# A change to a kernel

A Trainium2 kernel in Tile for eight cores. Each change is traced through the code before it is run; then its result is given, and at the end why.

## The inputs

From the reference program:

~~~python
kernel_name = 'mk_macaron_d1_jaxref_r8_fd63cd'
_drawn_inputs = setup_float32
def setup_float32(seed: int=0):
    np.random.seed(seed)
    _w = jnp.asarray
    def _L0_attn_setup():
        import jax, jax.numpy as jnp
        import numpy as np
        B, N, D = (2, 256, 128)
        H, FD, HD = (16, 16, 64)
        ENC = 64
        EPS = 1e-12
        RD = 4.0
        RRD = 2.0
        R2 = float(np.sqrt(2.0))
        def taylor_exp(x):
            x2 = (x[..., :, None] * x[..., None, :]).reshape(*x.shape[:-1], FD * FD) / R2
            return jnp.concatenate([jnp.ones_like(x[..., :1]), x / RRD, x2 / RD], axis=-1)
        key = jax.random.key(0)
        ks = jax.random.split(key, 7)
        s = 1.0 / np.sqrt(D)
        x = jax.random.normal(ks[0], (B, N, D), dtype=jnp.float32)
        Wq = jax.random.normal(ks[1], (H * FD, D), dtype=jnp.float32) * s
        Wk = jax.random.normal(ks[2], (H * FD, D), dtype=jnp.float32) * s
        Wv = jax.random.normal(ks[3], (H * HD, D), dtype=jnp.float32) * s
        Wk_enc = jax.random.normal(ks[4], (H * FD, D), dtype=jnp.float32) * s
        Wv_enc = jax.random.normal(ks[5], (H * HD, D), dtype=jnp.float32) * s
        Wout = jax.random.normal(ks[6], (D, H * HD), dtype=jnp.float32) * s
        return {'x': x, 'Wq': Wq, 'Wk': Wk, 'Wv': Wv, 'Wk_enc': Wk_enc, 'Wv_enc': Wv_enc, 'Wout': Wout}
    _L0_attn_in = _L0_attn_setup()
    def _L0_ffn_setup():
        import jax, jax.numpy as jnp
        import numpy as np
        from math import ceil
        CAPACITY_FACTOR = 2.0
        MIN_CAPACITY = 4
        key = jax.random.key(0)
        ks = jax.random.split(key, 4)
        B, S, D, Di, E = (4, 256, 128, 512, 8)
        x = jax.random.normal(ks[0], (B, S, D), dtype=jnp.float32)
        Wr = jax.random.normal(ks[1], (D, E), dtype=jnp.float32) * D ** (-0.5)
        W1 = jax.random.normal(ks[2], (E, D, Di), dtype=jnp.float32) * D ** (-0.5)
        b1 = jnp.zeros((E, Di), dtype=jnp.float32)
        W2 = jax.random.normal(ks[3], (E, Di, D), dtype=jnp.float32) * Di ** (-0.5)
        b2 = jnp.zeros((E, D), dtype=jnp.float32)
        return {'x': x, 'Wr': Wr, 'W1': W1, 'b1': b1, 'W2': W2, 'b2': b2}
    _L0_ffn_in = _L0_ffn_setup()
    _d = {'L0_attn_x': _L0_attn_in['x'], 'L0_attn_Wq': _L0_attn_in['Wq'], 'L0_attn_Wk': _L0_attn_in['Wk'], 'L0_attn_Wv': _L0_attn_in['Wv'], 'L0_attn_Wk_enc': _L0_attn_in['Wk_enc'], 'L0_attn_Wv_enc': _L0_attn_in['Wv_enc'], 'L0_attn_Wout': _L0_attn_in['Wout'], 'L0_ffn_Wr': _L0_ffn_in['Wr'], 'L0_ffn_W1': _L0_ffn_in['W1'], 'L0_ffn_b1': _L0_ffn_in['b1'], 'L0_ffn_W2': _L0_ffn_in['W2'], 'L0_ffn_b2': _L0_ffn_in['b2']}
    _x0 = _d['L0_attn_x']
    _d['L0_attn_x'] = jax.random.normal(jax.random.fold_in(jax.random.key(0), 1), (16, 256, 128), dtype=_x0.dtype)
    del _x0
    return _d
def setup_float32(seed=0):
    import zlib
    import numpy as np
    out = dict(_drawn_inputs(seed))
    spreads = {'L0_ffn_b1': (0.0, 0.1), 'L0_ffn_b2': (0.0, 0.1)}
    factors = {}
    for name, (base, spread) in spreads.items():
        noise = np.random.default_rng([zlib.crc32(name.encode()), seed]).standard_normal(out[name].shape)
        drawn = base * np.exp(spread * noise) if base else spread * noise
        out[name] = jnp.asarray(drawn.astype(out[name].dtype))
    for name, factor in factors.items():
        out[name] = (out[name] * factor).astype(out[name].dtype)
    return out
def setup_inputs():
    return {k: jnp.asarray(v).astype(jnp.bfloat16) for k, v in setup_float32(0).items()}
~~~

## The kernel

This version passes the check below.

~~~python
from contextlib import nullcontext
import numpy as np
import ml_dtypes
import concourse.bass as bass
from concourse import mybir
from concourse.libnrt import ArmIdentity, PhysicalAddress, get_dma_mask_from_physical
F32 = mybir.dt.float32
BF16 = mybir.dt.bfloat16
F16 = mybir.dt.float16
ACTF = mybir.ActivationFunctionType
ALU = mybir.AluOpType
AX = mybir.AxisListType
GROUPS = [list(range(8))]
NT = 16
ROUNDS = 5
HP = 400
CAP = 1024
def input_shard_spec():
    return {"L0_attn_x": (("core_a", "core_b", "hbm"), None, None)}
def _consts():
    bf = ml_dtypes.bfloat16
    p = np.arange(128)
    t = p % NT
    dif = np.eye(128)
    dif[127, :] -= 1.0
    cb = np.concatenate([np.eye(128), dif], 1).astype(np.float32).astype(bf)
    offs = [(t + 1) / 17.0 ** (r + 1) for r in range(ROUNDS)] + [0.0 * t]
    selt = (t[:, None] == np.arange(NT + 1)[None, :])
    upd = np.zeros((128, ROUNDS, NT + 1))
    for r in range(ROUNDS):
        upd[:, r, :NT] = -(17.0 ** -(r + 1))
        upd[:, r, NT] = NT * 17.0 ** -(r + 1) + offs[r + 1] - (offs[r] if r else 0.0)
    msk = np.stack([(p // 16) % 2 == 0, (p // 16) % 2 == 1], 1)
    cf = np.concatenate([np.eye(128), offs[0][:, None], msk, selt, upd.reshape(128, -1)], 1).astype(np.float32)
    return cb, cf
class Pump:
    def __init__(self):
        self.q = []
    def add(self, gen):
        self.q.append([gen, 0])
    def slot(self):
        for it in list(self.q):
            if it[1] > 0:
                it[1] -= 1
                continue
            try:
                n = next(it[0])
                it[1] = (n or 1) - 1
            except StopIteration:
                self.q.remove(it)
    def drain(self):
        while self.q:
            for it in self.q:
                it[1] = 0
            self.slot()
def kernel(tc, ins, outs):
    nc = tc.nc
    x_in = ins["L0_attn_x"]
    out = outs[0]
    V, S, G, T = nc.vector, nc.scalar, nc.gpsimd, nc.tensor
    with tc.sbuf_pool(name="cst", bufs=1) as cp, tc.sbuf_pool(name="wk", bufs=2) as wp, \
            tc.psum_pool(name="ps", bufs=2) as pp:
        def px_t(dt=F32, name="px"):
            return pp.tile([128, 512], dt, name=name, tag="px", bufs=2)
        def one(dt=F32, name="one"):
            return pp.tile([128, 512 if dt == F32 else 1024], dt, name=name, tag="one", bufs=2)
        def big(name="big"):
            return pp.tile([128, 512], F32, name=name, tag="big", bufs=3)
        def aux(dt=F32, name="aux"):
            return pp.tile([128, 512 if dt == F32 else 1024], dt, name=name, tag="aux", bufs=1)
        cb_, cf_ = _consts()
        xb = cp.tile([128, 4, 128], BF16, name="xb")
        nc.sync.dma_start(out=xb[:], in_=x_in[:, :, :].rearrange("b (c p) d -> p (b c) d", p=128))
        cb = cp.tile([128, 256], BF16, name="cb")
        S.dma_start(out=cb[:], in_=nc.inline_tensor(cb_, name="c_b")[:, :])
        wr = cp.tile([128, 8], BF16, name="wr")
        S.dma_start(out=wr[:], in_=ins["L0_ffn_Wr"][:, :])
        S.preload_act_table_set("gelu_and_others")
        cf = cp.tile(list(cf_.shape), F32, name="cf")
        nc.sync.dma_start(out=cf[:], in_=nc.inline_tensor(cf_, name="c_f")[:, :])
        w1 = cp.tile([128, 8, 512], BF16, name="w1")
        w1p = cp.tile([128, 8, 512], BF16, name="w1p")
        w2 = cp.tile([128, 8, 4, 128], BF16, name="w2")
        w1r = cp.tile([128, 6, 512], BF16, name="w1r")
        w1rs = ins["L0_ffn_W1"][:, 127:128, :].rearrange("e d h -> d e h").to_broadcast([128, 8, 512])
        w1s = ins["L0_ffn_W1"][:, :, :].rearrange("e d h -> d e h")
        w2s = ins["L0_ffn_W2"][:, :, :].rearrange("e (p c) d -> p e c d", c=4)
        nc.sync.dma_start(out=w1[:, 0:2], in_=w1s[:, 0:2])
        nc.sync.dma_start(out=w1p[127:128, :, :], in_=ins["L0_ffn_b1"][:, :])
        nc.sync.dma_start(out=w1[:, 2:4], in_=w1s[:, 2:4])
        nc.sync.dma_start(out=w2[:, 0:2], in_=w2s[:, 0:2])
        nc.sync.dma_start(out=w1r[:, 0:2], in_=w1rs[:, 2:4])
        nc.sync.dma_start(out=w1[:, 4:8], in_=w1s[:, 4:8])
        nc.sync.dma_start(out=w2[:, 2:4], in_=w2s[:, 2:4])
        nc.sync.dma_start(out=w1r[:, 2:6], in_=w1rs[:, 4:8])
        nc.sync.dma_start(out=w2[:, 4:8], in_=w2s[:, 4:8])
        identb, dif = cb[:, 0:128], cb[:, 128:256]
        identf = cf[:, 0:128]
        thr0 = cf[:, 128:129]
        mska = cf[:, 129:131]
        NU = ROUNDS * (NT + 1)
        warm = cp.tile([128, 512], BF16, name="warm")
        V.memset(warm[:], 1.0)
        nhalf = cp.tile([128, 4], F32, name="nhalf")
        V.memset(nhalf[:], -0.5)
        nones = cp.tile([128, 128], F32, name="nones")
        V.memset(nones[:], -1.0 / 128)
        hib = {}
        for f in (1, 2):
            for b in range(2):
                h = cp.tile([128, 2, 128], BF16, name="hi%d%d" % (f, b))
                G.memset(h[:, :, 127:128], 1.0)
                hib[f, b] = h
        gbp = [cp.tile([128, 128], BF16, name="gbp%d" % f) for f in range(2)]
        for f in range(2):
            G.memset(gbp[f][:], 0.0)
        def prep_w1(e, eng):
            p = px_t(name="pw")
            T.matmul(p[:], lhsT=dif, rhs=w1[:, e, :], start=True, stop=True)
            if eng is S:
                S.copy(w1p[0:127, e, :], p[0:127, :])
            else:
                V.tensor_copy(w1p[0:127, e, :], p[0:127, :])
        def sub_w1(e, ne):
            V.tensor_tensor(w1p[0:127, e:e + ne, :], w1[0:127, e:e + ne, :], w1r[0:127, e - 2:e - 2 + ne, :], ALU.subtract)
        def eng_last(eng):
            return [i for i in nc.cur_bb.bb.instructions if i.engine == eng][-1]
        def dve_last():
            return [i for i in nc.cur_bb.bb.instructions if i.engine == mybir.EngineType.DVE][-1]
        last = {}
        def stats(x, nm, b):
            st = wp.tile([128, 2, 6], F32, name=nm + "st", tag="st", bufs=2)
            mv = wp.tile([128, 2, 2], F32, name=nm + "mv", tag="mv", bufs=4)
            for k in range(2):
                V.bn_stats(st[:, k, :], x[:, 2 * b + k, :])
            for k in range(2):
                V.bn_aggr(mv[:, k, :], st[:, k, :])
            ve = wp.tile([128, 2], F32, name=nm + "ve", tag="ve", bufs=2)
            V.tensor_scalar(ve[:], mv[:, :, 1], 1e-5, None, ALU.add)
            rs = wp.tile([128, 2], F32, name=nm + "rs", tag="rs", bufs=4)
            last["pow"] = G.tensor_tensor(rs[:], ve[:], nhalf[:, 0:2], ALU.pow).ins
            return mv, rs
        def hi_of(x, nm, b, mv, rs, eng=None):
            hi = hib[1 if nm == "f1" else 2, b]
            for k in range(2):
                (eng or V).tensor_scalar(hi[:, k, 0:127], x[:, 2 * b + k, 0:127], mv[:, k, 0:1], rs[:, k:k + 1], ALU.subtract, ALU.mult)
            return hi
        def hi_T(hi, hiT, b):
            pt = one(BF16, name="pt")
            for k in range(2):
                T.transpose(pt[:, k * 128:(k + 1) * 128], hi[:, k, :], identb)
            V.tensor_copy(hiT[:, b * 256:(b + 1) * 256], pt[:, 0:256])
        def xhat1(x, nm, b, mv, rs, hiT):
            hi_T(hi_of(x, nm, b, mv, rs), hiT, b)
        wrc = cp.tile([128, 8], F32, name="wrc")
        def scores(nm, pl, b0, nb, rss, sc, scr):
            raw = pl.rearrange("p (b e) -> p b e", e=8)
            mx = wp.tile([128, nb], F32, name=nm + "mx", tag="mx", bufs=2)
            V.tensor_reduce(mx[:], raw, AX.X, ALU.max)
            lg = wp.tile([128, nb, 8], F32, name=nm + "lg", tag="lg", bufs=2)
            V.tensor_tensor(lg[:], raw, mx[:, :, None].to_broadcast([128, nb, 8]), ALU.subtract)
            for j, rs in enumerate(rss):
                V.tensor_tensor(lg[:, 2 * j:2 * j + 2], lg[:, 2 * j:2 * j + 2], rs[:, :, None].to_broadcast([128, 2, 8]), ALU.mult)
            th = wp.tile([128, nb, 8], F32, name=nm + "th", tag="th", bufs=2)
            S.activation(th[:], lg[:], ACTF.Tanh, scale=-0.5)
            V.tensor_scalar(th[:], th[:], 1.0, None, ALU.add)
            V.reciprocal(th[:], th[:])
            V.tensor_scalar(th[:], th[:], 2.0, -1.0, ALU.mult, ALU.add)
            sm = wp.tile([128, nb], F32, name=nm + "sm", tag="sm", bufs=2)
            V.tensor_reduce(sm[:], th[:], AX.X, ALU.add)
            V.reciprocal(sm[:], sm[:])
            for j in range(nb // 2):
                V.tensor_tensor(scr[:, b0 + 2 * j:b0 + 2 * j + 2], th[:, 2 * j:2 * j + 2, :, None].to_broadcast([128, 2, 8, NT]),
                                sm[:, 2 * j:2 * j + 2, None, None].to_broadcast([128, 2, 8, NT]), ALU.mult)
            V.tensor_tensor(sc[:, b0:b0 + nb, :], th[:],
                            sm[:, :, None].to_broadcast([128, nb, 8]), ALU.mult)
        def keyrep(nm, scr, kb, b):
            kT = one(name="kT")
            for k in range(2):
                T.transpose(kT[:, k * 128:(k + 1) * 128], scr[:, 2 * b + k].rearrange("p e t -> p (e t)"), identf)
            (S.copy if nm == "f2" and b == 0 else V.tensor_copy)(kb[:, b * 256:(b + 1) * 256], kT[:, 0:256])
        def pool_last():
            return [i for i in nc.cur_bb.bb.instructions if i.engine == mybir.EngineType.Pool][-1]
        def search(nm, sc, kb, gates, wait1, wait2):
            fi = 0 if nm == "f1" else 1
            if nm == "f1":
                yield 2
                with tc.issue_after([i for i in nc.cur_bb.bb.instructions if i.engine == mybir.EngineType.PE][-1]):
                    keyrep("f1", scr, kb1, 0)
                    keyrep("f1", scr, kb1, 1)
            vals = cp.tile([128, 512], F32, name=nm + "vals")
            with tc.collective(replica_groups=GROUPS, shared_outs=[vals[:]], sems=1) as cc:
                inc = cc.remote_dma_broadcast_einops(vals[:], kb[:], remote_sem=cc.sems[0],
                                                     rearrange="R (S t) n -> S (R t) n")
                cc.wait_inc(cc.sems[0], inc, acquire=[vals[:]])
            if nm == "f1":
                late_dmas()
            yield wait1
            upd = upds[fi]
            thr = thr0
            def count(thr):
                junk = wp.tile([128, 512], BF16, name=nm + "junk", tag="junk")
                cnt = wp.tile([128, 1], F16, name=nm + "cnt", tag="cnt")
                cnt_ins[0] = V.tensor_scalar(junk[:], vals[:], thr, None, ALU.is_ge, ALU.add, accum_out=cnt[:])
                return cnt
            cnt_ins = [None]
            n0 = len(nc.cur_bb.bb.instructions)
            with tc.issue_after(last["evac"]):
                cnt = count(thr)
            last["hold"] = [i for i in nc.cur_bb.bb.instructions[n0:] if i.engine == mybir.EngineType.DVE][0]
            if True:
                for r in range(ROUNDS):
                    pc = aux(name="pc")
                    yield 2 if r or nm == "f1" else 1
                    with tc.issue_after(eng_last(mybir.EngineType.PE)):
                        T.matmul(pc[:, 0:NT + 1], lhsT=cnt[:, 0:1].to_broadcast([128, 128]), rhs=selt[:], start=True, stop=True)
                    if r:
                        V.tensor_tensor(upd[:, r, NT:NT + 1], thr, upd[:, r, NT:NT + 1], ALU.add)
                    jk = wp.tile([128, NT + 1], F32, name=nm + "jk", tag="jk")
                    thrt = wp.tile([128, 1], F32, name=nm + "thr", tag="thr", bufs=3)
                    V.scalar_tensor_tensor(jk[:], pc[:, 0:NT + 1], CAP - 0.5, upd[:, r, :], ALU.is_lt, ALU.mult, accum_out=thrt[:])
                    thr = thrt[:, 0:1]
                    if r + 1 < ROUNDS:
                        cnt = count(thr)
            lov = thrt
            trecv = wp.tile([128, 8, 1], F32, name=nm + "trecv", tag="trecv")
            with tc.collective(replica_groups=GROUPS, shared_outs=[trecv[:]], sems=1) as cc:
                inc = cc.remote_dma_broadcast_einops(trecv[:], lov[:], remote_sem=cc.sems[0],
                                                     repeat="R p f -> S p R f")
                cc.wait_inc(cc.sems[0], inc, acquire=[trecv[:]])
            yield wait2
            yield from hp(gating(nm, fi, trecv, sc, gates))
        def gating(nm, fi, trecv, sc, gates):
            g = wp.tile([128, 4, 8], F32, name=nm + "g", tag="g")
            with tc.issue_after(last["evac"]):
                V.tensor_tensor(g[:], sc[:], trecv[:].rearrange("p r f -> p f r").to_broadcast([128, 4, 8]), ALU.is_ge)
            gf = wp.tile([128, 4, 8], F32, name=nm + "gf", tag="gf")
            V.scalar_tensor_tensor(gf[:], g[:], 0.5, sc[:], ALU.mult, ALU.mult)
            gb = gbp[fi]
            last["hold"] = V.tensor_copy(gb[:, 0:32], gf[:].rearrange("p b e -> p (b e)")).ins
            yield 1
            pg = aux(BF16, name="pg")
            with tc.issue_after(eng_last(mybir.EngineType.PE)):
                T.transpose(pg[:, 0:128], gb[:], identb)
            last["pehold"] = eng_last(mybir.EngineType.PE)
            gates["gf"] = gf
            for b in range(2 if nm == "f2" else 1):
                dg = wp.tile([128, 16, 128], BF16, name=nm + "dg", tag="dg%d" % b, bufs=1)
                gv = gf[:, 2 * b:2 * b + 2, :].rearrange("p k e -> p (k e)")
                nv, na = (0, 8) if b else (8, 0)
                if nm == "f1":
                    nv = 7
                G.affine_select(dg[:, nv:16 - na, :], gv[:, nv:16 - na, None].to_broadcast([128, 16 - nv - na, 128]), [[0, 16 - nv - na], [1, 128]],
                                ALU.is_equal, 0.0, base=0, channel_multiplier=-1)
                for j in range(16 - na, 16):
                    S.activation(dg[:, j, :], identb, ACTF.Copy, scale=gv[:, j:j + 1])
                for j in range(nv):
                    V.tensor_scalar(dg[:, j, :], identb, gv[:, j:j + 1], None, ALU.mult)
                    if b == 0 and j == (6 if nm == 'f1' else 2):
                        gT = wp.tile([128, 128], BF16, name=nm + "gT", tag="gT")
                        V.tensor_copy(gT[:], pg[:, 0:128])
                        gates["gT"] = gT
                yield 2
                gates["dg%d" % b] = dg
        def hp(gen):
            while True:
                with tc.high_priority(offset=HP):
                    try:
                        n = next(gen)
                    except StopIteration:
                        return
                yield n
        def combine(nm, b, gates, xes, x, x_out):
            while "dg%d" % b not in gates or len(xes[b]) < 8:
                yield 1
            pa = (aux if b else one)(name="pa")
            T.matmul(pa[:, 0:256], lhsT=gates["gT"][:], rhs=b2bd[:, b * 256:(b + 1) * 256],
                     start=True, stop=False, skip_group_check=True)
            dg = gates["dg%d" % b]
            for e in range(8):
                for k in range(2):
                    T.matmul(pa[:, k * 128:(k + 1) * 128], lhsT=dg[:, k * 8 + e, :], rhs=xes[b][e][:, k * 128:(k + 1) * 128],
                             start=False, stop=e == 7, skip_group_check=True)
            last["pehold"] = eng_last(mybir.EngineType.PE)
            last["hold"] = V.tensor_tensor(x_out[:, 2 * b:2 * b + 2, :].rearrange("p b d -> p (b d)"), pa[:, 0:256],
                                           x[:, 2 * b:2 * b + 2, :].rearrange("p b d -> p (b d)"), ALU.add).ins
        units = [(b, e) for b in range(2) for e in range(8)]
        def ffn_main(nm, hiT, xes, pump, hook=None):
            ph = {}
            hs = {}
            def w1m(u):
                b, e = units[u]
                if hook:
                    hook(u)
                h = wp.tile([128, 4, 256], BF16, name=nm + "h", tag="h", bufs=3)
                hold = last.pop("pehold", None)
                for cc in range(2):
                    p = big()
                    for c in range(2):
                        with tc.issue_after(hold) if hold is not None else nullcontext():
                          T.matmul(p[:, c * 256:(c + 1) * 256], lhsT=w1p[:, e, 2 * cc + c::4], rhs=hiT[:, b * 256:(b + 1) * 256],
                                 start=True, stop=True)
                    S.activation(h[:, 2 * cc:2 * cc + 2].rearrange("p c t -> p (c t)"), p[:], ACTF.Gelu)
                hs[u] = h
            w1m(0)
            for u in range(16):
                b, e = units[u]
                if u + 1 < 16:
                    w1m(u + 1)
                pump.slot()
                h = hs.pop(u)
                px = px_t()
                for k in range(2):
                    for c in range(4):
                        T.matmul(px[:, k * 128:(k + 1) * 128], lhsT=h[:, c, k * 128:(k + 1) * 128], rhs=w2[:, e, c, :],
                                 start=(c == 0), stop=(c == 3))
                with tc.issue_after(last["hold"]) if last.get("hold") is not None else nullcontext():
                    if nm == "f1" and b and "x1" in gates1:
                        acc1(e, px)
                        xes[b].append(None)
                    else:
                        xe = wp.tile([128, 256], BF16, name=nm + "xe", tag="xe", bufs=16)
                        if nm == "f2" and u in (3, 5, 7):
                            S.copy(xe[:], px[:, 0:256])
                        else:
                            last["evac"] = V.tensor_copy(xe[:], px[:, 0:256]).ins
                        xes[b].append(xe)
                last["hold"] = None
                pump.slot()
        def zero(t, sl=None):
            ap = t[:].bitcast(F32)
            G.memset(ap, 0.0)
        b2bd = cp.tile([128, 512], BF16, name="b2bd")
        zero(b2bd)
        wqn = cp.tile([128, 2, 128], BF16, name="wqn")
        wkn = cp.tile([128, 2, 128], BF16, name="wkn")
        wken = cp.tile([128, 2, 128], BF16, name="wken")
        wvn = cp.tile([128, 8, 128], BF16, name="wvn")
        wven = cp.tile([128, 8, 128], BF16, name="wven")
        won = cp.tile([128, 8, 128], BF16, name="won")
        for tl, k in ((wqn, "Wq"), (wkn, "Wk"), (wken, "Wk_enc")):
            nc.sync.dma_start(out=tl[:], in_=ins["L0_attn_" + k][:, :].rearrange("(p c) d -> p c d", c=2))
        def late_dmas():
            with tc.issue_after(pool_last()):
                G.memset(wven[0:1, 0, 0:2], 0.0)
                zero(qpt[1])
                for e in every:
                    G.memset(e[:].rearrange("p r d -> p (r d)").bitcast(F32), 0.0)
            first = nc.sync.dma_start(out=wven[:], in_=ins["L0_attn_Wv_enc"][:, :].rearrange("(p c) d -> p c d", c=8)).ins
            with tc.issue_after(first):
                nc.sync.dma_start(out=wvn[:], in_=ins["L0_attn_Wv"][:, :].rearrange("(p c) d -> p c d", c=8))
                nc.sync.dma_start(out=won[:], in_=ins["L0_attn_Wout"][:, :].rearrange("d (c h) -> d c h", c=8))
                for b in range(4):
                    nc.sync.dma_start(out=b2bd[8 * b:8 * b + 8, b * 128:(b + 1) * 128], in_=ins["L0_ffn_b2"][:, :])
        every = [cp.tile([128, 8, 256], BF16, name="every%d" % b) for b in range(2)]
        vt = cp.tile([128, 4, 16, 65], BF16, name="vt")
        vbdt = cp.tile([128, 2080], BF16, name="vbd")
        vbd = vbdt[:].rearrange("p (b r s e) -> p b r s e", b=2, r=8, s=2)
        G.memset(vt[:, :, :, 64:65], 1.0)
        zero(vbdt)
        for s in range(2):
            G.memset(vbd[64 * s:64 * s + 64, :, :, s, 64:65], 1.0)
        x1 = cp.tile([128, 4, 128], F32, name="x1")
        x2 = cp.tile([128, 4, 128], F32, name="x2")
        x3 = cp.tile([128, 4, 128], BF16, name="x3")
        hiT1 = cp.tile([128, 512], BF16, name="hiT1")
        hiT2 = cp.tile([128, 512], BF16, name="hiT2")
        xT = cp.tile([128, 512], F32, name="xT")
        xTb = cp.tile([128, 512], BF16, name="xTb")
        wr3 = cp.tile([128, 3, 8], BF16, name="wr3")
        wrt = cp.tile([128, 8], F32, name="wrt")
        sc1 = cp.tile([128, 4, 8], F32, name="sc1")
        sc2 = cp.tile([128, 4, 8], F32, name="sc2")
        kb1 = cp.tile([128, 512], F32, name="kb1")
        scr = cp.tile([128, 4, 8, NT], F32, name="scr")
        kb2 = cp.tile([128, 512], F32, name="kb2")
        selt = cp.tile([128, NT + 1], F16, name="selt")
        upds = [cp.tile([128, ROUNDS, NT + 1], F32, name="upd%d" % f) for f in range(2)]
        wrf = cp.tile([128, 8], F32, name="wrf")
        def dummy(n):
            for _ in range(n):
                T.matmul(pwm[:, 0:512], lhsT=warm[:, 0:128], rhs=warm[:], start=True, stop=True)
        pwm = big(name="pwm")
        with tc.manual_schedule(engines={mybir.EngineType.PE, mybir.EngineType.DVE, mybir.EngineType.Activation}):
            dummy(6)
            st0 = stats(xb, "f1", 0)
            pt = one(BF16, name="ptx")
            for b in range(4):
                T.transpose(pt[:, b * 128:(b + 1) * 128], xb[:, b, :], identb)
            S.copy(xTb[:], pt[:, 0:512])
            V.tensor_copy(wrf[:], wr[:])
            st1 = stats(xb, "f1", 1)
            ps = one(name="pse")
            T.matmul(ps[:, 0:8], lhsT=nones[:], rhs=wrf[:], start=True, stop=True)
            prep_w1(0, S)
            V.tensor_tensor(wrc[:], ps[:, 0:8], wrf[:], ALU.add)
            V.tensor_copy(wr3[:, 0, :], wrc[:])
            V.tensor_tensor(wrt[:], wrc[:], wr3[:, 0, :], ALU.subtract)
            hi0 = hi_of(xb, "f1", 0, *st0)
            V.tensor_copy(wr3[:, 1, :], wrt[:])
            V.tensor_tensor(wr3[:, 2, :], wrt[:], wr3[:, 1, :], ALU.subtract)
            dummy(1)
            hi_T(hi0, hiT1, 0)
            pl = px_t(name="pl")
            for b in range(4):
                for j in range(3):
                    T.matmul(pl[:, b * 8:(b + 1) * 8], lhsT=xTb[:, b * 128:(b + 1) * 128], rhs=wr3[:, j, :], start=j == 0, stop=j == 2)
            prep_w1(1, S)
        with tc.issue_after(last["pow"]):
            G.tensor_copy(selt[:], cf[:, 131:132 + NT])
            for u in upds:
                G.tensor_copy(u[:].rearrange("p r j -> p (r j)"), cf[:, 132 + NT:132 + NT + NU])
        with tc.high_priority():
            scores("f1", pl[:, 0:32], 0, 4, [st0[1], st1[1]], sc1, scr)
        xhat1(xb, "f1", 1, *st1, hiT1)
        wqT = cp.tile([128, 256], BF16, name="wqT")
        wkT = cp.tile([128, 256], BF16, name="wkT")
        wkeT = cp.tile([128, 256], BF16, name="wkeT")
        wvT = cp.tile([128, 1024], BF16, name="wvT")
        wveT = cp.tile([128, 1024], BF16, name="wveT")
        woT = cp.tile([128, 8, 128], BF16, name="woT")
        def weights():
            yield 11
            for src, dst, n in ((wqn, wqT, 2), (wkn, wkT, 2), (wken, wkeT, 2), (wvn, wvT, 8), (wven, wveT, 8), (won, None, 8)):
                p = one(BF16, name="pwt")
                for j in range(n):
                    T.transpose(p[:, j * 128:(j + 1) * 128], src[:, j, :], identb)
                pv = p[:, 0:n * 128].rearrange("d (c p) -> d c p", c=n)
                if dst is None:
                    S.copy(woT[:], pv)
                else:
                    S.copy(dst[:].rearrange("d (p c) -> d c p", c=n), pv)
                yield 2
        q3 = cp.tile([128, 2, 2, 3, 256], BF16, name="q3")
        qpt = [cp.tile([128, 6144], BF16, name="qpad%d" % b) for b in range(2)]
        qpad = [q[:].rearrange("p (g i s n) -> p g i s n", g=2, i=4, s=3) for q in qpt]
        with tc.issue_after(last["pow"]):
            zero(qpt[0])
        kT_ = cp.tile([128, 2, 2, 256], BF16, name="kT_")
        kez = cp.tile([128, 2, 2, 2, 64], BF16, name="kez")
        xaT = cp.tile([128, 512], BF16, name="xaT")
        x1p = cp.tile([128, 4, 128], F32, name="x1p")
        def attn_in(b):
            mv, rs = stats(x1, "at", b)
            yield 2
            xa = wp.tile([128, 2, 128], BF16, name="xa", tag="hi", bufs=2)
            for k in range(2):
                V.tensor_scalar(xa[:, k, :], x1[:, 2 * b + k, :], mv[:, k, 0:1], rs[:, k:k + 1], ALU.subtract, ALU.mult)
            yield 1
            pt = one(BF16, name="pt")
            for k in range(2):
                T.transpose(pt[:, k * 128:(k + 1) * 128], xa[:, k, :], identb)
            xt = xaT[:, b * 256:(b + 1) * 256]
            V.tensor_copy(xt, pt[:, 0:256])
            xt2 = wp.tile([128, 2, 64], BF16, name="xt2", tag="xt2", bufs=2)
            V.tensor_copy(xt2[:], pt[:, None, 0:64].to_broadcast([128, 2, 64]))
            yield 1
            p = one(name="pq")
            for g in range(2):
                T.matmul(p[:, g * 256:(g + 1) * 256], lhsT=wqT[:, g * 128:(g + 1) * 128], rhs=xt, start=True, stop=True)
            S.copy(q3[:, b, :, 2, :], p[:].rearrange("p (g n) -> p g n", g=2))
            p = one(name="pke")
            for g in range(2):
                T.matmul(p[:, g * 64:(g + 1) * 64], lhsT=wkeT[:, g * 128:(g + 1) * 128], rhs=xt[:, 0:64], start=True, stop=True)
            for s in range(2):
                S.activation(kez[:, b, :, s, :], p[:, 0:128].rearrange("p (g n) -> p g n", g=2), ACTF.Copy, scale=mska[:, s:s + 1])
            yield 1
            for s in range(2):
                V.tensor_scalar(q3[:, b, :, s, :], q3[:, b, :, 2, :], mska[:, s:s + 1], None, ALU.mult)
            for i in range(4):
                sl = slice(32 * i, 32 * i + 32)
                if b == 0 and i < 2:
                    V.tensor_copy(qpad[b][sl, 0, i], q3[sl, b, 0])
                    dm = nc.sync.dma_start(out=qpad[b][sl, 1, i], in_=q3[sl, b, 1]).ins
                else:
                    dm = nc.sync.dma_start(out=qpad[b][sl, :, i], in_=q3[sl, b]).ins
            p = one(name="pk_")
            for g in range(2):
                T.matmul(p[:, g * 256:(g + 1) * 256], lhsT=wkT[:, g * 128:(g + 1) * 128], rhs=xt, start=True, stop=True)
            S.copy(kT_[:, b], p[:].rearrange("p (g n) -> p g n", g=2))
            with tc.issue_after(dm):
                for n in range(2):
                    for c in range(2):
                        nc.sync.dma_start(out=x1p[64 * n:64 * n + 64, 2 * b + c, :], in_=x1[c::2, 2 * b + n, :])
            for hf in range(2):
                yield 1
                for k in range(2):
                    p = one(name="pv")
                    T.matmul(p[:], lhsT=xt[:, k * 128:(k + 1) * 128], rhs=wvT[:, hf * 512:(hf + 1) * 512], start=True, stop=True)
                    f = S.copy
                    f(vt[:, 2 * b + k, hf * 8:hf * 8 + 8, 0:64], p[:].rearrange("p (h d) -> p h d", d=64))
                p = one(name="pve")
                T.matmul(p[:], lhsT=xt2[:].rearrange("p s n -> p (s n)"), rhs=wveT[:, hf * 512:(hf + 1) * 512], start=True, stop=True)
                for s in range(2):
                    f = S.copy if s else V.tensor_copy
                    f(vbd[64 * s:64 * s + 64, b, hf * 4:hf * 4 + 4, s, 0:64],
                      p[64 * s:64 * s + 64, :].rearrange("p (r s e) -> p r s e", s=2, e=64)[:, :, s, :])
            ready.add(b)
        ready = set()
        ynT = [cp.tile([128, 8, 2, 128], BF16, name="ynT%d" % b) for b in range(2)]
        def attn_S(b, pr):
            g, i = divmod(pr, 4)
            q = qpad[b][:, g, i]
            P = wp.tile([128, 1024], BF16, name="P", tag="P", bufs=4)
            ps = big(name="psx")
            T.matmul(ps[:], lhsT=kT_[:, b, g, 0:128], rhs=q[:, 0:2, :].rearrange("p s n -> p (s n)"), start=True, stop=True)
            S.activation(P[:, 0:512], ps[:], ACTF.Square, scale=0.25, bias=1.0)
            ps = big(name="psy")
            pv = ps[:].rearrange("p (s n) -> p s n", s=2)
            T.matmul(pv[:, :, 0:128], lhsT=kT_[:, b, g, 128:256], rhs=q[:, 0:2, 128:256], start=True, stop=True)
            T.matmul(pv[:, :, 128:256], lhsT=kez[:, b, g].rearrange("p s n -> p (s n)"),
                     rhs=q[:, 2, :].rearrange("p (s n) -> p s n", s=2), start=True, stop=True)
            S.activation(P[:, 512:1024], ps[:], ACTF.Square, scale=0.25, bias=1.0)
            V.tensor_scalar(P[:], P[:], 1.0, None, ALU.add)
            dv = P[:].rearrange("p (j n) -> p j n", j=4)[:, :, 0:128]
            G.affine_select(dv, dv, [[0, 4], [1, 128]], ALU.is_ge, 0.0, base=0, channel_multiplier=-1)
            return P
        def attn_AV(b, pr, P):
            py = px_t(name="py")
            va = vt[:, 2 * b, 2 * pr:2 * pr + 2, :]
            vc = vt[:, 2 * b + 1, 2 * pr:2 * pr + 2, :]
            ve = vbd[:, b, pr].rearrange("p h e -> p (h e)")
            T.matmul(py[:, 0:130], lhsT=P[:, 640:768], rhs=ve, start=True, stop=False, skip_group_check=True)
            for s in range(2):
                T.matmul(py[:, s * 65:s * 65 + 65], lhsT=P[:, s * 256:s * 256 + 128], rhs=va[:, s, :], start=False, stop=s == 1,
                         skip_group_check=True)
            T.matmul(py[:, 130:260], lhsT=P[:, 896:1024], rhs=ve, start=True, stop=False, skip_group_check=True)
            for s in range(2):
                o = py[:, 130 + s * 65:195 + s * 65]
                T.matmul(o, lhsT=P[:, s * 256 + 128:s * 256 + 256], rhs=va[:, s, :], start=False, stop=False, skip_group_check=True)
                T.matmul(o, lhsT=P[:, 512 + s * 256:640 + s * 256], rhs=vc[:, s, :], start=False, stop=s == 1, skip_group_check=True)
            yv = py[:, 0:260].rearrange("p (h e) -> p h e", e=65)
            zz = wp.tile([128, 4], F32, name="zz", tag="zz")
            V.tensor_scalar(zz[:], yv[:, :, 64], 2e-12, None, ALU.add)
            V.reciprocal(zz[:], zz[:])
            yn = wp.tile([128, 4, 64], BF16, name="yn", tag="yn", bufs=3)
            V.tensor_tensor(yn[:], yv[:, :, 0:64], zz[:, :, None].to_broadcast([128, 4, 64]), ALU.mult)
            return yn
        pyts = {}
        def attn_T(b, pr, yn):
            if pr % 2 == 0:
                pyts[b] = aux(BF16, name="pyt")
            pyt = pyts[b]
            o = (pr % 2) * 256
            for n in range(2):
                T.transpose(pyt[:, o + n * 128:o + (n + 1) * 128], yn[:, 2 * n:2 * n + 2, :].rearrange("p h e -> p (h e)"), identb)
            if pr % 2:
                (S.copy if pr % 4 == 3 else V.tensor_copy)(ynT[b][:, pr - 1:pr + 1].rearrange("p r n t -> p (r n t)"), pyt[:, 0:512])
        def attn_out(b):
            po = one(name="po")
            for n in range(2):
                for pr in range(8):
                    T.matmul(po[:, n * 128:(n + 1) * 128], lhsT=ynT[b][:, pr].rearrange("p n t -> p (n t)")[:, n::2], rhs=woT[:, pr, :], start=pr == 0, stop=pr == 7)
            V.tensor_tensor(x2[:, 2 * b:2 * b + 2, :].rearrange("p b d -> p (b d)"), po[:, 0:256],
                            x1p[:, 2 * b:2 * b + 2, :].rearrange("p b d -> p (b d)"), ALU.add)
        f2s = {}
        def ffn2_in(b):
            mv, rs = stats(x2, "f2", b)
            f2s[b] = rs
            pt = one(name="ptf")
            for k in range(2):
                T.transpose(pt[:, k * 128:(k + 1) * 128], x2[:, 2 * b + k, :], identf)
            S.copy(xT[:, b * 256:(b + 1) * 256], pt[:, 0:256])
            return mv, rs
        def ffn2_hi(b, mv, rs):
            hi = hi_of(x2, "f2", b, mv, rs)
            hi_T(hi, hiT2, b)
        def ffn2_key(b):
            pl = one(name="pl2")
            for k in range(2):
                T.matmul(pl[:, k * 8:(k + 1) * 8], lhsT=xT[:, (2 * b + k) * 128:(2 * b + k + 1) * 128], rhs=wrc[:], start=True, stop=True)
            scores("f2", pl[:, 0:16], 2 * b, 2, [f2s[b]], sc2, scr)
        pump = Pump()
        xes1 = [[], []]
        gates1 = {}
        def hook1(u):
            e = {0: 2, 1: 3, 3: 4, 4: 5, 5: 6, 6: 7}.get(u)
            if e:
                with tc.issue_after(dve_last()):
                    sub_w1(e, 1)
        def acc1(e, src):
            gf = gates1["gf"]
            for k in range(2):
                V.scalar_tensor_tensor(x1[:, 2 + k, :], src[:, k * 128:(k + 1) * 128], gf[:, 2 + k, e:e + 1], x1[:, 2 + k, :],
                                       ALU.mult, ALU.add)
        def att_prep(b):
            if b == 0:
                yield from combine("f1", b, gates1, xes1, xb, x1)
            else:
                while "gT" not in gates1:
                    yield 1
                yield 4
                pa = aux(name="pa")
                T.matmul(pa[:, 0:256], lhsT=gates1["gT"][:], rhs=b2bd[:, 256:512], start=True, stop=True)
                V.tensor_tensor(x1[:, 2:4, :].rearrange("p b d -> p (b d)"), pa[:, 0:256],
                                xb[:, 2:4, :].rearrange("p b d -> p (b d)"), ALU.add)
                gates1["x1"] = 1
                for e in range(len(xes1[1])):
                    acc1(e, xes1[1][e])
                    yield 1
                while len(xes1[1]) < 8:
                    yield 1
            yield from attn_in(b)
        pump.add(search("f1", sc1, kb1, gates1, 4, 4))
        pump.add(weights())
        pump.add(hp(att_prep(0)))
        pump.add(hp(att_prep(1)))
        ffn_main("f1", hiT1, xes1, pump, hook1)
        while 0 not in ready:
            pump.slot()
        seq = [(b, pr) for b in range(2) for pr in range(8)]
        Ps, yns = {}, {}
        def f2prep0():
            m0 = ffn2_in(0)
            yield 3
            with tc.issue_after(dve_last()):
                hi = hi_of(x2, "f2", 0, *m0)
            yield 1
            hi_T(hi, hiT2, 0)
        def step(t):
            if t < len(seq):
                b, pr = seq[t]
                while b not in ready:
                    pump.slot()
                Ps[t] = attn_S(b, pr)
            if 0 <= t - 2 < len(seq):
                b, pr = seq[t - 2]
                yns[t - 2] = attn_AV(b, pr, Ps.pop(t - 2))
            if 0 <= t - 4 < len(seq):
                b, pr = seq[t - 4]
                attn_T(b, pr, yns.pop(t - 4))
                if (b, pr) == (0, 7):
                    attn_out(0)
                    pump.add(f2prep0())
        for t in range(len(seq)):
            step(t)
            pump.slot()
        pump.drain()
        xes2 = [[], []]
        gates2 = {}
        if True:
            for t in range(len(seq), len(seq) + 4):
                step(t)
                if t == len(seq):
                    ffn2_key(0)
            attn_out(1)
            keyrep("f2", scr, kb2, 0)
            m1 = ffn2_in(1)
            ffn2_key(1)
            hi = hi_of(x2, "f2", 1, *m1)
            pump.drain()
        def f2bg():
            yield 6
            hi_T(hi, hiT2, 1)
            yield 5
            keyrep("f2", scr, kb2, 1)
            yield from search("f2", sc2, kb2, gates2, 4, 4)
        ov = out[:, :, :].rearrange("(r b) (p c) d -> p r b (c d)", p=128, b=2)
        def finish(b):
            yield from combine("f2", b, gates2, xes2, x2, x3)
        pump.add(f2bg())
        pump.add(hp(finish(0)))
        ffn_main("f2", hiT2, xes2, pump)
        pump.drain()
        pump.add(finish(1))
        pump.drain()
        phys = {}
        for k in range(128):
            phys[ArmIdentity(k, n=128).logical] = k
        with tc.collective(replica_groups=GROUPS, shared_outs=[e[:] for e in every], sems=2) as cc:
            for arm in tc.SwitchCoreId([mybir.EngineType.Pool], n=128):
                r = arm.logical % 8
                root = phys[arm.logical - r]
                pa_ = PhysicalAddress.from_phys(root)
                for b in range(2):
                    cc.remote_dma(every[b][:, r, :], x3[:, 2 * b:2 * b + 2, :].rearrange("p b d -> p (b d)"),
                                  remote_sem=cc.sems[b], pid=pa_.pnc, routing_id=pa_.rid,
                                  dma_engine_mask=get_dma_mask_from_physical(arm.pa.phys, root))
                if r == 0:
                    for b in range(2):
                        inc = sum(bin(get_dma_mask_from_physical(phys[arm.logical + q], root)).count("1") for q in range(8))
                        cc.wait_inc(cc.sems[b], inc, acquire=[every[b][:]])
        for b in range(2):
            nc.sync.dma_start(out=ov[:, :, b], in_=every[b][:])
~~~

## The check

Each version is built for the chip and then run in the instruction-level simulator with its race detector on. The run must end, and the outputs must be finite and agree with the reference within bounds. A version can fail by a data race, a semaphore race, a deadlock, NaN or inf, wrong values, a read of memory that it has not written, or a refusal by the build. The simulator fills memory that was never written with NaN and refuses most reads of bytes that still belong to an earlier tile. Tile gives a tile its slot at its first write; tiles of one tag take their slots in the order in which the code first writes them, while other ready work may be reordered; a deadlock over slots is found when the kernel is built.

## Change 1, to the kernel above

~~~diff
--- before.py
+++ after.py
@@ -16,7 +16,9 @@
 HP = 400
 CAP = 1024
 def input_shard_spec():
-    return {"L0_attn_x": (("core_a", "core_b", "hbm"), None, None)}
+    c8 = ("core_a", "core_b", "hbm")
+    return {"L0_attn_x": (c8, None, None), "L0_attn_Wq": (c8, None), "L0_attn_Wk": (c8, None), "L0_attn_Wk_enc": (c8, None),
+            "L0_attn_Wv": (c8, None), "L0_attn_Wv_enc": (c8, None), "L0_attn_Wout": (None, c8)}
 def _consts():
     bf = ml_dtypes.bfloat16
     p = np.arange(128)
@@ -88,6 +90,11 @@
         nc.sync.dma_start(out=w1[:, 0:2], in_=w1s[:, 0:2])
         nc.sync.dma_start(out=w1p[127:128, :, :], in_=ins["L0_ffn_b1"][:, :])
         nc.sync.dma_start(out=w1[:, 2:4], in_=w1s[:, 2:4])
+        wnat = cp.tile([128, 4, 128], BF16, name="wnat")
+        for j, k in enumerate(("Wv", "Wv_enc", "Wout")):
+            nc.sync.dma_start(out=wnat[:, j, :], in_=ins["L0_attn_" + k][:, :])
+        for j, k in enumerate(("Wq", "Wk", "Wk_enc")):
+            nc.sync.dma_start(out=wnat[32 * j:32 * j + 32, 3, :], in_=ins["L0_attn_" + k][:, :])
         nc.sync.dma_start(out=w2[:, 0:2], in_=w2s[:, 0:2])
         nc.sync.dma_start(out=w1r[:, 0:2], in_=w1rs[:, 2:4])
         nc.sync.dma_start(out=w1[:, 4:8], in_=w1s[:, 4:8])
@@ -195,6 +202,7 @@
                 cc.wait_inc(cc.sems[0], inc, acquire=[vals[:]])
             if nm == "f1":
                 late_dmas()
+                gather_weights()
             yield wait1
             upd = upds[fi]
             thr = thr0
@@ -332,26 +340,13 @@
             G.memset(ap, 0.0)
         b2bd = cp.tile([128, 512], BF16, name="b2bd")
         zero(b2bd)
-        wqn = cp.tile([128, 2, 128], BF16, name="wqn")
-        wkn = cp.tile([128, 2, 128], BF16, name="wkn")
-        wken = cp.tile([128, 2, 128], BF16, name="wken")
-        wvn = cp.tile([128, 8, 128], BF16, name="wvn")
-        wven = cp.tile([128, 8, 128], BF16, name="wven")
-        won = cp.tile([128, 8, 128], BF16, name="won")
-        for tl, k in ((wqn, "Wq"), (wkn, "Wk"), (wken, "Wk_enc")):
-            nc.sync.dma_start(out=tl[:], in_=ins["L0_attn_" + k][:, :].rearrange("(p c) d -> p c d", c=2))
         def late_dmas():
             with tc.issue_after(pool_last()):
-                G.memset(wven[0:1, 0, 0:2], 0.0)
                 zero(qpt[1])
                 for e in every:
                     G.memset(e[:].rearrange("p r d -> p (r d)").bitcast(F32), 0.0)
-            first = nc.sync.dma_start(out=wven[:], in_=ins["L0_attn_Wv_enc"][:, :].rearrange("(p c) d -> p c d", c=8)).ins
-            with tc.issue_after(first):
-                nc.sync.dma_start(out=wvn[:], in_=ins["L0_attn_Wv"][:, :].rearrange("(p c) d -> p c d", c=8))
-                nc.sync.dma_start(out=won[:], in_=ins["L0_attn_Wout"][:, :].rearrange("d (c h) -> d c h", c=8))
-                for b in range(4):
-                    nc.sync.dma_start(out=b2bd[8 * b:8 * b + 8, b * 128:(b + 1) * 128], in_=ins["L0_ffn_b2"][:, :])
+            for b in range(4):
+                nc.sync.dma_start(out=b2bd[8 * b:8 * b + 8, b * 128:(b + 1) * 128], in_=ins["L0_ffn_b2"][:, :])
         every = [cp.tile([128, 8, 256], BF16, name="every%d" % b) for b in range(2)]
         vt = cp.tile([128, 4, 16, 65], BF16, name="vt")
         vbdt = cp.tile([128, 2080], BF16, name="vbd")
@@ -413,24 +408,21 @@
         with tc.high_priority():
             scores("f1", pl[:, 0:32], 0, 4, [st0[1], st1[1]], sc1, scr)
         xhat1(xb, "f1", 1, *st1, hiT1)
-        wqT = cp.tile([128, 256], BF16, name="wqT")
-        wkT = cp.tile([128, 256], BF16, name="wkT")
-        wkeT = cp.tile([128, 256], BF16, name="wkeT")
-        wvT = cp.tile([128, 1024], BF16, name="wvT")
-        wveT = cp.tile([128, 1024], BF16, name="wveT")
-        woT = cp.tile([128, 8, 128], BF16, name="woT")
+        wmine = cp.tile([128, 480], BF16, name="wmine")
+        wall = cp.tile([128, 8, 480], BF16, name="wall")
+        wqk = cp.tile([128, 3, 256], BF16, name="wqk")
         def weights():
-            yield 11
-            for src, dst, n in ((wqn, wqT, 2), (wkn, wkT, 2), (wken, wkeT, 2), (wvn, wvT, 8), (wven, wveT, 8), (won, None, 8)):
-                p = one(BF16, name="pwt")
-                for j in range(n):
-                    T.transpose(p[:, j * 128:(j + 1) * 128], src[:, j, :], identb)
-                pv = p[:, 0:n * 128].rearrange("d (c p) -> d c p", c=n)
-                if dst is None:
-                    S.copy(woT[:], pv)
-                else:
-                    S.copy(dst[:].rearrange("d (p c) -> d c p", c=n), pv)
-                yield 2
+            yield 1
+            p = one(BF16, name="pwt")
+            for j in range(4):
+                n = 96 if j == 3 else 128
+                T.transpose(p[:, j * 128:j * 128 + n], wnat[0:n, j, :], identb[0:n, 0:n])
+            V.tensor_copy(wmine[:], p[:, 0:480])
+        def gather_weights():
+            with tc.collective(replica_groups=GROUPS, shared_outs=[wall[:]], sems=1) as cc:
+                inc = cc.remote_dma_broadcast_einops(wall[:], wmine[:], remote_sem=cc.sems[0], repeat="R p f -> S p R f")
+                cc.wait_inc(cc.sems[0], inc, acquire=[wall[:]])
+            G.tensor_copy(wqk[:].rearrange("p j (r c) -> p j r c", r=8), wall[:, :, 384:480].rearrange("p r (j c) -> p j r c", j=3))
         q3 = cp.tile([128, 2, 2, 3, 256], BF16, name="q3")
         qpt = [cp.tile([128, 6144], BF16, name="qpad%d" % b) for b in range(2)]
         qpad = [q[:].rearrange("p (g i s n) -> p g i s n", g=2, i=4, s=3) for q in qpt]
@@ -457,11 +449,11 @@
             yield 1
             p = one(name="pq")
             for g in range(2):
-                T.matmul(p[:, g * 256:(g + 1) * 256], lhsT=wqT[:, g * 128:(g + 1) * 128], rhs=xt, start=True, stop=True)
+                T.matmul(p[:, g * 256:(g + 1) * 256], lhsT=wqk[:, 0, g * 128:(g + 1) * 128], rhs=xt, start=True, stop=True)
             S.copy(q3[:, b, :, 2, :], p[:].rearrange("p (g n) -> p g n", g=2))
             p = one(name="pke")
             for g in range(2):
-                T.matmul(p[:, g * 64:(g + 1) * 64], lhsT=wkeT[:, g * 128:(g + 1) * 128], rhs=xt[:, 0:64], start=True, stop=True)
+                T.matmul(p[:, g * 64:(g + 1) * 64], lhsT=wqk[:, 2, g * 128:(g + 1) * 128], rhs=xt[:, 0:64], start=True, stop=True)
             for s in range(2):
                 S.activation(kez[:, b, :, s, :], p[:, 0:128].rearrange("p (g n) -> p g n", g=2), ACTF.Copy, scale=mska[:, s:s + 1])
             yield 1
@@ -476,7 +468,7 @@
                     dm = nc.sync.dma_start(out=qpad[b][sl, :, i], in_=q3[sl, b]).ins
             p = one(name="pk_")
             for g in range(2):
-                T.matmul(p[:, g * 256:(g + 1) * 256], lhsT=wkT[:, g * 128:(g + 1) * 128], rhs=xt, start=True, stop=True)
+                T.matmul(p[:, g * 256:(g + 1) * 256], lhsT=wqk[:, 1, g * 128:(g + 1) * 128], rhs=xt, start=True, stop=True)
             S.copy(kT_[:, b], p[:].rearrange("p (g n) -> p g n", g=2))
             with tc.issue_after(dm):
                 for n in range(2):
@@ -486,11 +478,11 @@
                 yield 1
                 for k in range(2):
                     p = one(name="pv")
-                    T.matmul(p[:], lhsT=xt[:, k * 128:(k + 1) * 128], rhs=wvT[:, hf * 512:(hf + 1) * 512], start=True, stop=True)
+                    T.matmul(p[:], lhsT=xt[:, k * 128:(k + 1) * 128], rhs=wall[:, 4 * hf:4 * hf + 4, 0:128], start=True, stop=True)
                     f = S.copy
                     f(vt[:, 2 * b + k, hf * 8:hf * 8 + 8, 0:64], p[:].rearrange("p (h d) -> p h d", d=64))
                 p = one(name="pve")
-                T.matmul(p[:], lhsT=xt2[:].rearrange("p s n -> p (s n)"), rhs=wveT[:, hf * 512:(hf + 1) * 512], start=True, stop=True)
+                T.matmul(p[:], lhsT=xt2[:].rearrange("p s n -> p (s n)"), rhs=wall[:, 4 * hf:4 * hf + 4, 128:256], start=True, stop=True)
                 for s in range(2):
                     f = S.copy if s else V.tensor_copy
                     f(vbd[64 * s:64 * s + 64, b, hf * 4:hf * 4 + 4, s, 0:64],
@@ -550,7 +542,7 @@
             po = one(name="po")
             for n in range(2):
                 for pr in range(8):
-                    T.matmul(po[:, n * 128:(n + 1) * 128], lhsT=ynT[b][:, pr].rearrange("p n t -> p (n t)")[:, n::2], rhs=woT[:, pr, :], start=pr == 0, stop=pr == 7)
+                    T.matmul(po[:, n * 128:(n + 1) * 128], lhsT=ynT[b][:, pr].rearrange("p n t -> p (n t)")[:, n::2], rhs=wall[:, pr, 256:384], start=pr == 0, stop=pr == 7)
             V.tensor_tensor(x2[:, 2 * b:2 * b + 2, :].rearrange("p b d -> p (b d)"), po[:, 0:256],
                             x1p[:, 2 * b:2 * b + 2, :].rearrange("p b d -> p (b d)"), ALU.add)
         f2s = {}
~~~

### Trace

1. Hunks in order.
- `input_shard_spec`: six attention weights become per-core shards. Wq, Wk and Wk_enc are 256/8 = 32 rows; Wv and Wv_enc are 1024/8 = 128 rows; Wout is 1024/8 = 128 columns.
- New tile `wnat` [128,4,128], filled by six DMAs on the sync queue.
- `search`, f1 only: `gather_weights()` after `late_dmas()`.
- `wqn`…`won` and their loads go, with the `wven` memset and the `issue_after(first)` chain; the four `b2bd` DMAs stay.
- `wqT`…`woT` go; `wmine` [128,480], `wall` [128,8,480] and `wqk` [128,3,256] come. `weights()` makes one `one`-tag tile instead of six. `gather_weights` adds a collective with one semaphore and a Pool copy.
- Five reads in `attn_in` and one in `attn_out` move to `wqk` and `wall`.

2. Fill of `wnat`. Slots 0, 1 and 2 each take a [128,128] shard: Wv, Wv_enc, Wout. Slot 3 takes rows 0:32 Wq, 32:64 Wk and 64:96 Wk_enc. Rows 96:128 of slot 3 are never written. Does anything read them? `n = 96 if j == 3 else 128` with `wnat[0:n, j, :]` reads 0:96 only. Closed.

3. Transposes in `weights()`. For j = 0, 1, 2 the outputs are columns 0:128, 128:256 and 256:384. For j = 3 the input is [96,128], the identity `identb[0:96, 0:96]`, and the output [128,96] at 384:480. The contraction of 96 partitions starts at 0. The bf16 tile of 1024 columns is 2 KiB, one bank, and all runs are even and start on 4-byte boundaries, which is the case where the Trainium skill's PSUM page says each transposed 2-byte element lands at its own address. `V.tensor_copy(wmine[:], p[:, 0:480])` reads 3·128 + 96 = 480 columns, all written. It reads PSUM on the Vector engine, which is legal.

4. Is `wmine` written, in code order, before the gather reads it? The pump order is search, weights, att_prep(0), att_prep(1). Slot 1: search yields 2, so its counter is 1; weights yields 1, counter 0. Slot 2: search's counter goes 1 to 0 and it is skipped; weights runs the transposes and the copy, and ends. Slot 3: search runs `keyrep` twice, the `vals` collective, `late_dmas()` and `gather_weights()`. The write of `wmine` is therefore traced one slot before the read. Removing an item while `slot` walks `list(self.q)` skips nobody. Closed by `yield 2` against `yield 1`.

5. Names. `search` calls `gather_weights`, defined further down, but the generator's body first runs in `ffn_main("f1", …)`, after all definitions. `wall`, `wmine` and `wqk` exist by then.

6. Layout of `wall`. The pattern `repeat="R p f -> S p R f"` is the one used for `trecv`, with f = 480 in place of 1, so `wall[:, R, :]` is core R's `wmine` and all eight blocks are filled. Does R match the shard number? In the final gather, core `r = arm.logical % 8` writes `every[b][:, r, :]`, stored at `"(r b)"` of the output, and its x came from the same `("core_a", "core_b", "hbm")` split; so shard number equals logical rank. `trecv`'s R already serves as expert number in `gating`, matching S of the key exchange, and `GROUPS` is `range(8)`. The orders agree.

7. Value paths.
- Old `wvT` was in natural order: `(p c)` on load, undone by `"d (p c) -> d c p"`. The new `wall[:, 4*hf:4*hf+4, 0:128]` gives rows 512·hf onward, 4·128 = 512, the same columns. For hf = 1 blocks 4..7 give 512..1023. Wv_enc at 128:256 is j = 1, as `pve` reads it.
- Old `woT[h, c, d]` was the transpose of columns c·128 onward. The new `wall[:, pr, 256:384]` is the transpose of shard pr: [h, d]. Equal at pr = 0, 3 and 7.
- `wqk[p, j, r*32+c] = wall[p, r, 384+32j+c]`: natural column order. `pq` reads j = 0, `pke` j = 2 and `pk_` j = 1, matching `("Wq", "Wk", "Wk_enc")`.

8. Legality of the new operands. The moving operand `wall[:, 4*hf:4*hf+4, 0:128]` is [128,4,128] with a block step of 480 elements, which cannot merge to one free dim, while the output `p[:]` is [128,512]. Does that fit? The partition comes from dim 0, the two free dims stay inside the row (largest column 7·480+127 < 3840), the count is 512 on both sides, and 512 fp32 fill one bank. Multi-dim moving operands are already used (`rhs=q[:, 0:2, 128:256]`), though there with an output of the same rank. Whether the builder compares ranks rather than counts is not printed; this stays a small open risk.
The Pool copy has three free dims, (j, r, c) = (3, 8, 32), on SBUF only. That fits the four-dim operand form, and each Q7 core reads its own partitions.

9. Orders around the collective. Remote cores write `wall`; nothing writes or reads it earlier, and it is a `bufs=1` tile of its own. `cc.wait_inc(..., acquire=[wall[:]])` is traced before the Pool copy and all PE reads, so Tile has those dependencies. `wmine` is never rewritten, so the outgoing DMA has no later writer. Its semaphore is its own (`sems=1`), so no other increment can meet its wait.

10. Can Pool wait for ever? Pool waits for `vals`, then for `wall`. `wall` needs every core's `wmine`, hence the PE transposes, the `wnat` DMAs and a DVE copy. None of these needs `vals`, `trecv` or `wall`. Should DVE issue the copy behind `count`, that waits only on `vals`, which comes from `kb1`, also free of `wall`. The `trecv` exchange may come later on Pool; nothing sent before it depends on it. Every core runs the same order. No cycle.

11. Tag `one` (2 slots). Sequence: ptx, pse, pt, pt, pwt, kT, kT, then pa and the rest. pwt is freed by the `wmine` copy; the kT tiles follow it and are freed by their copies. `keyrep` sits behind the last PE instruction, which does not depend on kT. No slot is held across a wait on a later tile.

12. Removed ordering. The `wven` memset and `first` held the late loads back. The `b2bd` DMAs now stand alone, yet `zero(b2bd)` is traced before them and writes the same bytes, so that order is tracked. The first read, `rhs=b2bd[...]` in `combine`, waits for `gT`, traced later than slot 3. `zero(qpt[1])` and the `every` memsets remain.

13. Space: removed 2·(3·512 + 3·2048) = 15360 B; added 1024 + 960 + 7680 + 1536 = 11200 B per partition. It shrinks.

14. Weighing. Shards, layouts, trace order and waits agree, and no failing line was found. The riskiest new access is the PE read of `wall` and `wqk`, filled by other cores; `cc.wait_inc(cc.sems[0], inc, acquire=[wall[:]])`, traced at slot 3 before any `attn_in`, closes it. The remaining doubt is the rank of the moving operand in step 8. The version is forecast to pass.

Verdict before the run: it passes the check (chance of passing: 85 in 100).

### Result

The version passed the check.

## Why change 1 passed

A near version read memory that it had not written, or went out of bounds:

~~~text
concourse.bass_interp.WorkerFailure: Worker process crashed during simulation: 1 (exit code 1), 7 (exit code 1)
Worker 1 raised RuntimeError: Attempt to read data for sbuf tensor wmine_275 (id: 60) accessed memory that's uninitialized
(The other workers' errors are in this exception's `raised`, and on stderr.)
~~~

From that version to this one:

~~~diff
--- before.py
+++ after.py
@@ -413,5 +413,5 @@
         wqk = cp.tile([128, 3, 256], BF16, name="wqk")
         def weights():
-            yield 2
+            yield 1
             p = one(BF16, name="pwt")
             for j in range(4):
~~~

The place that could most easily have broken is the order in which `wmine` is written and sent. Tile draws dependencies from the order in which accesses are traced. The broadcast in `gather_weights()` therefore waits for `V.tensor_copy(wmine[:], p[:, 0:480])` only if that copy is traced first.

`search` is added to the pump before `weights()`, and for f1 it begins with `yield 2`. In slot 1 both start. With `yield 1`, `weights()` resumes in slot 2, while `search` spends its count, and writes `wmine`; `search` resumes in slot 3 and traces the gather.

The near version differs only in `yield 2` inside `weights()`. Both generators then resume in slot 3, `search` first because it stands first in the list. The broadcast of `wmine` is traced before its writer, so nothing makes it wait. Worker 1's message says this: a read of `wmine_275` accessed memory that is uninitialized. Worker 7 also crashed; its own message is not printed.

After arrival, `acquire=[wall[:]]` makes this core's later reads of `wall`, the Pool copy into `wqk` among them, wait for the count. The rule on tracing order comes from the code and from Tile's tracking; the message confirms it.

On a chip. No chip run of this version is shown, and a pass in the simulator leaves that open.

The trace in hindsight. The forecast was right. Step 4 decided it: it ran the pump's counters and placed the write in slot 2 and the send in slot 3.

`cc.wait_inc` by default executes nothing and holds no engine; later accesses of the acquired buffers wait, here `G.tensor_copy(wqk[:]...` on Pool for `wall`. Step 10's finding of no cycle stands, since the `wmine` copy needs neither buffer. Step 14 counts `wqk` as filled by other cores, but this core's Pool copy fills it from `wall`.

Recounted and right: 480 columns, 15360 B removed, 11200 B added, largest column 7·480+127 = 3487 below 3840. The pass settles the doubt in step 8 about the rank of the moving operand, for the builder and simulator. Step 6 inferred the shard order partly from the output order; the values confirm it.

To carry over. When a change splits the producer and the sender of a buffer between two generators run by one pump, count the slots of both and confirm that the write is traced before the send, since a send traced first has no dependency on the later write.
